# A change to a kernel

A Trainium2 kernel in raw Bass. Each change is traced through the code before it is run; then its result is given, and at the end why.

## The inputs

From the reference program:

~~~python
kernel_name = 'mk_gnn_preln_d4_gnn_r8_d1b5dc'
~~~

The reference program's inputs, by name, type and shape:

~~~text
x: float32 [384, 1024]
src: int32 [6144]
dst: int32 [6144]
edge_type_5: int32 [6144]
edge_type_8: int32 [6144]
edge_weight: float32 [6144]
L0_gnn_edge_type_weights: float32 [4]
L0_gnn_wq: float32 [1024, 1024]
L0_gnn_bq: float32 [1024]
L0_gnn_wk: float32 [1024, 1024]
L0_gnn_bk: float32 [1024]
L0_gnn_wv: float32 [1024, 1024]
L0_gnn_bv: float32 [1024]
L0_gnn_wiq: float32 [1024, 1024]
L0_gnn_biq: float32 [1024]
L0_gnn_wik: float32 [1024, 1024]
L0_gnn_bik: float32 [1024]
L0_gnn_wiv: float32 [1024, 1024]
L0_gnn_biv: float32 [1024]
L0_gnn_wo: float32 [1024, 1024]
L0_gnn_bo: float32 [1024]
L1_gnn_weight: float32 [8, 1024, 1024]
L1_gnn_root: float32 [1024, 1024]
L1_gnn_bias: float32 [1024]
L1_gnn_w_gate: float32 [2048, 1024]
L1_gnn_b_gate: float32 [1024]
L2_gnn_W_self0: float32 [1024, 1024]
L2_gnn_W_neigh0: float32 [1024, 1024]
L2_gnn_b0: float32 [1024]
L2_gnn_W_self1: float32 [1024, 1024]
L2_gnn_W_neigh1: float32 [1024, 1024]
L2_gnn_b1: float32 [1024]
L3_gnn_bias: float32 [1024]
~~~

## The kernel

This version passes the check below. Parts that the changes do not touch are left out, as marked.

~~~python
from contextlib import ExitStack
import concourse.bass as bass
from concourse import mybir
ALU = mybir.AluOpType
ACT = mybir.ActivationFunctionType
AX = mybir.AxisListType
F32 = mybir.dt.float32
F32R = mybir.dt.float32r
I32 = mybir.dt.int32
P = 128
RING = 4
EPS = 1e-5
MASKED = -1e30
def need(eng, sem, value):
    if not (isinstance(value, int) and value <= 0):
        eng.wait_ge(sem, value)
# ... lines 17 to 23 left out
def build(nc, x, src, dst, et5, et8, ew, etw, wq, bq, wk, bk, wv, bv, wiq, biq, wik, bik, wiv, biv,
          wo, bo, rel_w, root, bias1, w_gate, b_gate, w_self0, w_neigh0, b0, w_self1, w_neigh1, b1,
          bias3, out):
    N, D = x.shape
    E = src.shape[0]
    R = rel_w.shape[0]
    H = 16
    DH = D // H
    NT = N // P
    KT = D // P
# ... lines 34 to 42 left out
    with ctx:
        def sb(name, shape, dt, scope=ctx):
            return scope.enter_context(nc.sbuf_tensor(name, shape, dt))
        def sem(name):
            return ctx.enter_context(nc.semaphore(name))
        xres = sb("xres", [P, NT, D], F32)
        ident = sb("ident", [P, P], F32)
# ... lines 50 to 70 left out
        brow = sb("brow", [P, D], F32)
# ... lines 72 to 94 left out
            acts = sb("acts", [P, 4, 2, KT, N], F32R, scope)
        with ExitStack() as scope:
            sb("places_0_2", [P, 3, 2, KT, N], F32R, scope)
            pt = [sb(f"pt_{s}", [P, 2, NT, N], F32R, scope) for s in ("hi", "lo")]
# ... lines 99 to 107 left out
        v_f = xres[:, :, :].rearrange("p t d -> p (t d)")[:, 2 * NT * N:2 * NT * N + 2 * N].rearrange(
            "p (b n) -> p b n", b=2)
        sc_x = xres[:, :, :].rearrange("p t d -> p (t d)")[:, 0:2 * NT * N].rearrange(
            "p (b t n) -> p b t n", b=2, t=NT)
        sc = [sc_x[:, i, :, :] for i in range(2)] + [sc_more[:, i, :, :] for i in range(2)]
        y_t = brow[:, 0:2 * N].rearrange("p (b n) -> p b n", b=2)
        with ExitStack() as scope:
            h = sb("h", [P, NT, D], F32, scope)
            h_row = [sb(f"h_row_{s}", [P, NT, D], F32R, scope) for s in ("hi", "lo")]
            h_t = [sb(f"h_t_{s}", [P, KT, N], F32R, scope) for s in ("hi", "lo")]
# ... lines 118 to 132 left out
        ps = ctx.enter_context(nc.psum_tensor("ps", [P, 8, 512], F32))
        names = """x_in edges_in etw_in bcol_in brow_in out_stored
            rows_stored mask_based tables_zeroed weights_zeroed mask_in weight_in
# ... lines 136 to 142 left out
            v_cleared v_made v_turned v_hi v_lo
            scores_ready scores_read exp_ready sum_inverted
            probs_turned pt_hi pt_lo pv_done spread_made spread_read pair_made pair_hi pair_lo last_lo
# ... lines 146 to 148 left out
            mid_ready x_based x_done w3_hi w3_lo out_based out_psum out_done
            vec_chain pool_chain sum_ready half_ready planes_made inv_made held_vec held_pool""".split()
        S = {n: sem(n) for n in names}
# ... lines 152 to 173 left out
        FIRST = KT // 2
        TURNS = NT + KT - FIRST
# ... lines 176 to 185 left out
        def landed(eng, signals, c):
            for q in range(GROUP):
                need(eng, signals[q], 16 * ((c - q + GROUP - 1) // GROUP))
        def others(c):
            g = c // GROUP % (CHUNKS // GROUP)
# ... lines 191 to 197 stand in the diff
            i = place_of_mean(q, k)
            return mean_f[:, i, :] if i < 2 else sc_more[:, 0, 0, :]
        def mean_of(q, k, a):
# ... lines 201 to 206 left out
        def _(sp_):
            x_rows = x.rearrange("(t p) d -> p t d", p=P)
            for nt in range(NT):
                sp_.dma_start(xres[:, nt, :], x_rows[:, nt, :]).then_inc(x_part[nt], 16)
            def key_rows(s):
                need(sp_, S["rows_free"], s - RING + 1)
# ... lines 213 to 226 left out
            def load(t0, rows_of, n):
                def four(i4):
                    for s in range(RING):
# ... lines 230 to 232 left out
                        elif t0 >= T_WO + RING:
# ... lines 234 to 244 left out
            def load_in_pieces(g, of_tile, before):
                for j in range(KT):
                    before(g * KT + j)
                    need(sp_, S["tile_turned"], g * KT + j - RING + 1)
# ... lines 249 to 286 left out
            sp_.dma_start(mask[:, :, :], plane(mask_d, 0)).then_inc(S["mask_in"], 16)
# ... lines 288 to 292 left out
            sp_.wait_ge(S["probs_turned"], H * NT)
            sp_.wait_ge(S["pair_lo"], H // 2 - 2)
# ... lines 295 to 324 left out
        def _(pe):
            def turn_edges():
                pe.wait_ge(S["edge_rows"], 1)
                for f in range(4):
                    mm = pe.transpose(ps[:, 0, EC * f:EC * f + EC], e_row[:, f, :], ident[0:EC, 0:EC])
                mm.then_inc(S["edges_turned"], 1)
            def turn(y, source, f):
                need(pe, S["turn_lo"], y - 1)
                for nt in range(NT):
                    mm = pe.transpose(ps[:, 6 + y % 2, P * nt:P * nt + P],
                                      source[:, nt, P * f:P * f + P], ident[:, :])
                mm.then_inc(S["turned"], 1)
            def turn_tile(y, source, nt, blocks=FIRST):
                need(pe, S["turn_lo"], y - 1)
                for k in range(blocks):
                    mm = pe.transpose(ps[:, 6 + y % 2, P * k:P * k + P],
                                      source[:, nt, P * k:P * k + P], ident[:, :])
                mm.then_inc(S["turned"], 1)
            def turn_weight(g, j):
# ... lines 344 to 346 left out
                for k in range(KT):
                    mm = pe.transpose(ps[:, 4 - 2 * (j % 2) + k // 4, P * (k % 4):P * (k % 4) + P],
                                      raw[j % RING][:, P * k:P * k + P], ident[:, :])
                mm.then_inc(S["weight_turned"], 1)
            def column_tile(g, j, a, ready=None):
                pe.wait_ge(S["w_lo"], g * KT + (j + 1))
                i = 0
                for k in range(KT):
                    if ready:
                        ready(k)
                    for stationary, moving in ((whi, 0), (whi, 1), (wlo, 0)):
                        mm = pe.matmul(ps[:, j % 2, 0:N], stationary[j % RING][:, k, :],
                                       acts[:, a, moving, k, :], start=i == 0, stop=i == 3 * KT - 1)
                        i += 1
                mm.then_inc(S["w_used"], 1)
            pe.wait_ge(S["ident_made"], 2)
            for n, (nt, k0, k1) in enumerate(START):
# ... lines 364 to 366 left out
                for k in range(k0, k1):
                    mm = pe.transpose(ps[:, 2 + 2 * nt + k // 4, P * (k % 4):P * (k % 4) + P],
                                      h0[:, nt, P * k:P * k + P], ident[:, :])
# ... lines 370 to 372 left out
            pe.transpose(ps[:, 2, 0:7 * KT], b_in[:, :], ident[0:7 * KT, 0:7 * KT]).then_inc(S["bcol_made"], 1)
# ... lines 374 to 378 left out
            def eight_tiles(g, a, first=0, ready=None):
                for j in range(first, KT):
                    pe.wait_ge(S["out_lo"], g * KT + (j - 1 + O_CREDIT))
                    column_tile(g, j, a, ready if j == 0 else None)
            def turn_v(j):
                pe.wait_ge(S["v_made"], j + 1)
                need(pe, S["v_lo"], j - 1)
                for m in range(NT):
# ... lines 387 to 396 stand in the diff
                    pe.wait_ge(S["scores_read"], 2)
                for n, (a, c) in enumerate(((0, 0), (0, 1), (1, 0))):
                    for e in range(2):
                        d = slice(DH * e, DH * e + DH)
                        mm = pe.matmul(ps[:, score_bank(pair, nt) + e, 0:N],
                                       acts[d, 0, a, pair, P * nt:P * nt + P],
# ... lines 403 to 408 stand in the diff
                        turn_weight(g + 1, j + 3 - KT)
                    if j == KT - 2:
                        scores(0, 0)
                    if j == KT - 1:
                        scores(0, 1)
                        scores(0, 2)
                    if j < 2:
# ... lines 416 to 422 stand in the diff
            with pe.Fori(1, 3) as g:
                eight_tiles(g, 0)
# ... lines 425 to 440 stand in the diff
                    pe.wait_ge(S["spread_read"], pair)
                else:
                    pe.wait_ge(S["v_lo"], KT)
                for nt in range(NT):
                    mm = pe.transpose(ps[:, 7, P * nt:P * nt + P], rinv_cols[:, pair % 2, nt, :], ident[:, :])
                mm.then_inc(S["spread_made"], 1)
            def weigh_values(o):
# ... lines 448 to 450 left out
                elif e == 0:
                    pe.wait_ge(S["v_lo"], KT - 1)
                    pe.wait_ge(S["v_cleared"], 2)
                pe.wait_ge(S["pt_lo"], (o + 1) * NT)
                pe.wait_ge(v_staged[e], 16 * (pair + 1))
                n = 0
                for m in range(NT):
                    for a, c in ((0, 0), (0, 1), (1, 0)):
                        mm = pe.matmul(ps[:, 6, 0:N], v_st[:, e, a, m, :], pt[c][:, o % 2, m, :],
                                       start=e == 0 and n == 0, stop=e == 1 and n == 3 * NT - 1, skip_group_check=True)
                        n += 1
                mm.then_inc(S["pv_done"], 1)
# ... lines 463 to 472 stand in the diff
                turn_probs(e, 2)
                turn_probs(o, 0)
                spread_sums(pair)
                if o + 1 < H:
                    scores(pair + 1, 2)
                turn_probs(o, 1)
                turn_probs(o, 2)
                weigh_values(e)
            weigh_values(H - 1)
            pe.wait_ge(S["scores_read"], H * NT)
# ... lines 483 to 486 left out
            def turn_y(j):
                pe.wait_ge(S["y_evacuated"], j + 1)
                need(pe, S["y_added"], j - 1)
                for nt in range(NT):
                    mm = pe.transpose(ps[:, 6 + j % 2, P * nt:P * nt + P],
                                      y_t[:, j % 2, P * nt:P * nt + P], ident[:, :])
                mm.then_inc(S["y_turned"], 1)
            for j in range(KT):
                if j + 2 < KT:
                    turn_weight(6, j + 2)
                need(pe, S["y_evacuated"], j - 1)
                column_tile(6, j, 0, None if j else pair_ready)
# ... lines 499 to 571 left out
                pe.wait_ge(S["mean_lo"], q * KT + (k + 2))
            def counts_in(r, i):
                return lambda: pe.wait_ge(rel_in[i], 16 * (r // 2 + 1) if isinstance(r, int) else r * 8 + 16 - 8 * i)
# ... lines 575 to 583 stand in the diff
                for nt in range(NT):
                    if (nt, -1) in units:
                        unit(units[nt, -1])
                    pe.wait_ge(S["turn_lo"], y0 + nt + 1)
                    for k in range(FIRST):
                        pe.wait_ge(S["w_lo"], t0 + k + 1)
                        mm = row_tile(t0 + k, k % RING, h_t, k, nt, first=k == 0)
                        if nt == NT - 1:
                            mm.then_inc(S["w_used"], 1)
                        if (nt, k) in units:
                            unit(units[nt, k])
                        if nt == NT - 1 and k % 2 == 0:
                            pe.wait_ge(S["h_ready"], H_ALL[max(q - R + 1, 0) + 1])
                            turn(rest + FIRST + k // 2, source, FIRST + k // 2)
                for k in range(FIRST, KT):
                    if k == KT - 1:
                        pe.wait_ge(S["row_lo"], (q - R + 1) * NT + NT if q >= R else NT)
                        start_relation(q, edges, ready, lambda: pe.wait_ge(S["turn_lo"], rest + KT))
                    pe.wait_ge(S["turn_lo"], rest + k + 1)
                    row_block(t0 + k, k % RING, h_t, k)
                    if k + 2 < KT:
                        turn(rest + k + 2, source, k + 2)
            def relation(q, t0, edges, last, following=None, ready=None):
                for k in range(KT):
                    if k < KT - 1:
                        sum_edges(q, edges, k + 1)
                    elif not last:
# ... lines 611 to 641 left out
            for k in range(KT):
                row_block(T_GX + k, k % RING, h_t, k, first=k == 0,
                          bank_free=(lambda nt: pe.wait_ge(S["u_ready"], 2 * nt + 2)) if k == 0 else None)
                turn(Y_U + k, u, k)
            for k in range(FIRST):
# ... lines 647 to 658 left out
            node_by_node(T_GU + FIRST, [(T_GU + k, u_t, k, turned_u(k)) for k in range(FIRST, KT)],
# ... lines 660 to 672 left out
            for nt in range(NT):
                for a, w in ((0, 0), (0, 1), (1, 0)):
                    if w == 0:
                        pe.wait_ge(S["turn_lo" if a else "turn_hi"], Y_H3 + nt + 1)
                    for k in range(NT):
# ... lines 678 to 684 stand in the diff
        def _(act):
            for f, field in enumerate((src, dst, et8, et5)):
                act.dma_start(e_in[:, f, :], field.rearrange("(c p) -> c p", p=P)).then_inc(S["edges_in"], 16)
# ... lines 688 to 693 left out
            def norm_relu(n, nt, target, parts):
                act.wait_ge(S["shift_ready"], NT * n + nt + 1)
                for part in parts:
                    act.activation(target[:, nt, part], xres[:, nt, part], ACT.Relu, bias=shift[:, nt, :],
                                   scale=rstd[:, nt, :]).then_inc(S["h_ready"], 1)
            def turned_high(y, target):
                act.wait_ge(S["turned"], y + 1)
                act.activation(target, ps[:, 6 + y % 2, 0:N], ACT.Copy).then_inc(S["turn_hi"], 1)
            def tile_turned_high(y, nt, blocks=FIRST):
                act.wait_ge(S["turned"], y + 1)
                act.activation(h_t[0][:, 0:blocks, P * nt:P * nt + P],
                               ps[:, 6 + y % 2, 0:P * blocks].rearrange("p (k n) -> p k n", n=P), ACT.Copy)\
                   .then_inc(S["turn_hi"], 1)
            def norm_relu_0(nt, k0, k1):
                act.wait_ge(S["shift_ready"], nt + 1)
                act.activation(h0[:, nt, :].rearrange("p (f b i) -> p b f i", f=KT, b=4)[:, :, k0:k1],
                               xres[:, nt, :].rearrange("p (b f i) -> p b f i", f=KT, b=4)[:, :, k0:k1],
                               ACT.Relu, bias=shift[:, nt, :], scale=rstd[:, nt, :]).then_inc(S["h_ready"], 1)
            def start_high(n):
                nt, k0, k1 = START[n]
                act.wait_ge(S["start_turned"], n + 1)
                act.activation(acts[:, 0, 0, k0:k1, P * nt:P * nt + P], start_block(nt, k0, k1), ACT.Copy)\
                   .then_inc(S["start_hi"], 1)
            HALVES = [slice(0, HALF), slice(HALF, D)]
            def tile_high(g, j):
                act.wait_ge(S["tile_turned"], g * KT + (j + 1))
                act.wait_ge(S["w_used"], g * KT + (j + 1))
                act.activation(whi[j % RING][:, :, :].rearrange("p f (c o) -> p f c o", c=4), wt_tiles[j % 2],
                               ACT.Copy).then_inc(S["w_hi"], 1)
            def column_high(g, j):
# ... lines 724 to 726 left out
                act.activation(whi[j % RING][:, :, :],
                               ps[:, b:b + 2, :].rearrange("p b (k n) -> p (b k) n", n=P), ACT.Copy)\
                   .then_inc(S["w_hi"], 1)
            def row_high(t, slot, use):
                act.wait_ge(raw_in[slot], use)
                act.wait_ge(S["w_used"], t + 1)
                act.activation(whi_row[slot], raw[slot][:, :], ACT.Copy).then_inc(S["w_hi"], 1)
            def row_high_at(t):
                row_high(t, t % RING, use_of_slot(t // KT, t % KT))
# ... lines 736 to 753 left out
            act.activation(ones_r[:, :], same[:, 0, 0:P], ACT.Copy).then_inc(S["ones_made"], 1)
            act.wait_ge(S["bcol_made"], 1)
            act.activation(bcol[:, :], ps[:, 2, 0:7 * KT], ACT.Copy).then_inc(S["bcol_made"], 1)
# ... lines 757 to 762 left out
                                   bias=bcol[:, bass.ds(g * KT + j, 1)]).then_inc(S["out_hi"], 1)
            def v_high(j):
                act.wait_ge(S["v_turned"], j + 1)
# ... lines 766 to 771 stand in the diff
                               bias=nmax[:, o % 4, nt:nt + 1],
                               accum_out=rsum[:, o % 4, nt:nt + 1]).then_inc(S["exp_ready"], 1)
            def value_tiles(g):
                for j in range(KT):
                    if j == KT - 2:
                        act.activation(unread[:, 0:1], epsc[:, :], ACT.Exp)
                    if j + 2 < KT:
# ... lines 779 to 784 stand in the diff
                                   bias=bcol[:, g * KT + j:g * KT + j + 1]).then_inc(S["v_made"], 1)
# ... lines 786 to 819 stand in the diff
                if more:
                    exp(o + 2, 1)
                probs_high(o, 1)
                probs_high(o, 2)
                if more:
                    exp(e + 2, 2)
                    exp(o + 2, 2)
# ... lines 827 to 829 left out
            act.wait_ge(S["probs_turned"], H * NT)
            act.dma_start(xres[:, :, :], x.rearrange("(t p) d -> p t d", p=P)).then_inc(S["x_in"], 16)
            pair_high(H // 2 - 1)
            act.activation(unread[:, 1:2], epsc[:, :], ACT.Sqrt)
            for j in range(KT):
                if j + 2 < KT:
                    column_high(6, j + 2)
                else:
                    row_high_at(T_WO + j + 2)
                act.wait_ge(S["w_used"], T_WO + j + 1 + W_CREDIT)
                need(act, S["y_turned"], j - 1)
                act.activation(y_t[:, j % 2, :], ps[:, j % 2, 0:N], ACT.Identity,
                               bias=bcol[:, T_WO + j:T_WO + j + 1]).then_inc(S["y_evacuated"], 1)
            def bias_row(b, last_use, count):
                act.wait_ge(S[last_use], count)
                act.dma_start(brow[:, :], b.partition_broadcast(P)).then_inc(S["brow_in"], 16)
            def row_parts(n):
                for nt in range(NT):
                    act.wait_ge(S["h_ready"], H_ALL[n + 1])
                    if n == 1:
                        act.wait_ge(S["w_used"], T_S0 + W_CREDIT)
                    if n == 2:
                        act.wait_ge(S["agg_ready"], (KT + 1) * (R + 1))
                    act.activation(h_row[0][:, nt, :], h[:, nt, :], ACT.Copy).then_inc(S["row_hi"], 1)
            def mean_high(q, k):
                act.wait_ge(S["agg_read"], q * (KT + 1) + (k + 2))
# ... lines 856 to 866 stand in the diff
            def relation(q, t0, last, more=True):
                for k in range(KT):
                    if isinstance(t0, int):
                        if t0 + k + 2 < T_END:
                            row_high_at(t0 + k + 2)
# ... lines 872 to 879 left out
            def last_relation(q, t0, more):
                for k in range(KT - 1):
                    if k < KT - 2:
                        row_high_at(t0 + k + 2)
                    act.wait_ge(S["w_used"], t0 + (k - 1 + W_CREDIT))
                    mean_high(q, k + 1)
                if more:
                    row_high_at(t0 + KT)
# ... lines 888 to 894 left out
            row_high_at(T_ROOT + 2)
            norm_relu(1, 1, h, FIRST_HALF)
            row_high_at(T_ROOT + 3)
# ... lines 898 to 906 left out
            for k in range(KT):
                row_high_at(T_GX + k + 2)
                turned_high(Y_U + k, u_t[0][:, k, :])
# ... lines 910 to 912 left out
                elif k <= NT:
                    act.activation(tanh_u[:, k - 1, :], u[:, k - 1, :], ACT.Tanh).then_inc(S["u_tanh"], 1)
            for k in range(KT - 2):
                row_high_at(T_GU + k + 2)
# ... lines 917 to 919 left out
            row_high_at(T_S0)
            row_high_at(T_S0 + 1)
            tile_turned_high(Y_H2, 0)
            row_high_at(T_S0 + 2)
            norm_std(2, 1)
            row_high_at(T_S0 + 3)
# ... lines 926 to 941 left out
            row_high_at(T_S1 + 1)
            row_high_at(T_S1 + 2)
            tile_turned_high(Y_MID + 1, 1)
            mid_relu(2, 0)
            row_high_at(T_S1 + 3)
# ... lines 947 to 952 left out
            act.activation(w3[0][:, :, :], mask[:, :, :], ACT.Copy).then_inc(S["w3_hi"], 1)
# ... lines 954 to 966 left out
        def _(dve):
# ... lines 968 to 974 left out
            def half_stats(nt, f):
                dve.bn_stats(stats[:, nt, f, :], xres[:, nt, HALF * f:HALF * f + HALF]).then_inc(S["half_stats_made"], 1)
# ... lines 977 to 1002 left out
            dve.scalar_tensor_tensor(e_row[:, REL_KEY, :], e_in[:, 2, :], float(N * N), e_row[:, KEY, :],
                                     ALU.mult, ALU.add).then_inc(S["edge_rows"], 1)
# ... lines 1005 to 1008 left out
            def meet(n):
# ... lines 1010 to 1013 left out
                need(dve, S["met_made"], n - 1)
# ... lines 1015 to 1021 left out
            def turned_low(y, target, hi):
                dve.wait_ge(S["turn_hi"], y + 1)
                dve.tensor_tensor(target, ps[:, 6 + y % 2, 0:N], hi.bitcast(F32), ALU.subtract).then_inc(S["turn_lo"], 1)
            def tile_turned_low(y, nt, blocks=FIRST):
                dve.wait_ge(S["turn_hi"], y + 1)
                cols = slice(P * nt, P * nt + P)
                dve.tensor_tensor(h_t[1][:, 0:blocks, cols],
                                  ps[:, 6 + y % 2, 0:P * blocks].rearrange("p (k n) -> p k n", n=P),
                                  h_t[0][:, 0:blocks, cols].bitcast(F32), ALU.subtract).then_inc(S["turn_lo"], 1)
            def turn_tile(g, j):
                need(dve, S["w_lo"], g * KT + (j - 1))
                dve.wait_ge(raw_in[j % RING], use_in_pieces(g, j))
                dve.transpose(wt[j % 2], raw[j % RING][:, :]).then_inc(S["tile_turned"], 1)
            def tile_low(g, j):
                dve.wait_ge(S["w_hi"], g * KT + (j + 1))
                dve.tensor_tensor(wlo[j % RING][:, :, :].rearrange("p f (c o) -> p f c o", c=4), wt_tiles[j % 2],
                                  whi[j % RING][:, :, :].bitcast(F32).rearrange("p f (c o) -> p f c o", c=4),
                                  ALU.subtract).then_inc(S["w_lo"], 1)
            def column_low(g, j):
                dve.wait_ge(S["w_hi"], g * KT + (j + 1))
                b = 4 - 2 * (j % 2)
                dve.tensor_tensor(wlo[j % RING][:, :, :],
                                  ps[:, b:b + 2, :].rearrange("p b (k n) -> p (b k) n", n=P),
                                  whi[j % RING][:, :, :].bitcast(F32), ALU.subtract).then_inc(S["w_lo"], 1)
            def start_low(n):
                nt, k0, k1 = START[n]
                dve.wait_ge(S["start_hi"], n + 1)
                dve.tensor_tensor(acts[:, 0, 1, k0:k1, P * nt:P * nt + P], start_block(nt, k0, k1),
                                  acts[:, 0, 0, k0:k1, P * nt:P * nt + P].bitcast(F32), ALU.subtract)\
# ... lines 1051 to 1066 left out
            link(dve.tensor_tensor(sp[:, 5, :], sp[:, 0, :], sp[:, 4, :], ALU.add))
# ... lines 1068 to 1071 left out
            for nt in range(NT):
                block_of = mask[:, nt, P * nt:P * nt + P]
                dve.scalar_tensor_tensor(block_of, ident[:, :], sp[:, 5, 3:4], block_of, ALU.mult, ALU.add)\
# ... lines 1075 to 1077 left out
            def row_low(t, slot):
                dve.wait_ge(S["w_hi"], t + 1)
                dve.tensor_tensor(wlo_row[slot], raw[slot][:, :], whi_row[slot].bitcast(F32), ALU.subtract)\
                   .then_inc(S["w_lo"], 1)
            def eight_tiles(g, a):
                for j in range(KT):
# ... lines 1084 to 1088 left out
                    dve.scalar_tensor_tensor(acts[:, a, 1, j, :], ps[:, j % 2, 0:N], bcol[:, bass.ds(g * KT + j, 1)],
                                             acts[:, a, 0, j, :].bitcast(F32), ALU.add, ALU.subtract)\
                       .then_inc(S["out_lo"], 1)
            def v_low(j):
                dve.wait_ge(S["v_hi"], j + 1)
# ... lines 1094 to 1099 stand in the diff
                hold(dve)
                dve.tensor_tensor_reduce(sc[o % 4][:, nt, :], ps[:, score_bank(o // 2, nt) + o % 2, 0:N], mask[:, nt, :],
                                         -SCALE, 3e38, ALU.add, ALU.min, nmax[:, o % 4, nt:nt + 1])\
                   .then_inc(S["scores_read"], 1)
            def invert_sums(o):
                d0 = DH * (o % 2)
                dve.wait_ge(S["exp_ready"], 6 * (o // 2) + 5 + o % 2)
# ... lines 1107 to 1109 left out
            def value_tiles(g):
                for j in range(KT):
                    if j + 3 < KT:
                        turn_tile(g, j + 3)
                    if j + 2 < KT:
# ... lines 1115 to 1137 stand in the diff
                dve.tensor_tensor(o_f[:, pair, :], ps[:, 6, 0:N], o_f[:, pair, :], ALU.mult)\
                   .then_inc(S["pair_made"], 1)
            v_low(KT - 1)
            invert_sums(0)
            invert_sums(1)
# ... lines 1143 to 1154 stand in the diff
                    make_pair(pair - 1)
                probs_low(e, 2)
                probs_low(o, 0)
                if more:
                    score_max(e + 2, 2)
                probs_low(o, 1)
                if more:
                    score_max(o + 2, 2)
                probs_low(o, 2)
                if more:
                    invert_sums(e + 2)
                    invert_sums(o + 2)
            def last_pair_low(pair):
                dve.wait_ge(S["pair_hi"], pair + 1)
                dve.tensor_tensor(acts[:, 0, 1, pair, :], o_f[:, pair, :],
                                  acts[:, 0, 0, pair, :].bitcast(F32), ALU.subtract).then_inc(S["last_lo"], 1)
            last_pair_low(H // 2 - 2)
            make_pair(H // 2 - 1)
            last_pair_low(H // 2 - 1)
            def add_y(j):
                dve.wait_ge(S["y_turned"], j + 1)
                dve.tensor_tensor(xres[:, :, P * j:P * j + P], xres[:, :, P * j:P * j + P],
                                  ps[:, 6 + j % 2, 0:N].rearrange("p (t n) -> p t n", t=NT), ALU.add)\
# ... lines 1178 to 1191 left out
            def read_sums(q, k):
                dve.wait_ge(S["agg_ready"], q * (KT + 1) + (k + 2))
                need(dve, S["mean_lo"], q * KT + k)
                dve.tensor_tensor(sums_of(q, k), ps[:, 7 - k % 2, 0:N], inv[:, :], ALU.mult)\
                   .then_inc(S["agg_read"], 1)
            def read_counts(q):
                dve.wait_ge(S["agg_ready"], q * (KT + 1) + 1)
                need(dve, S["agg_read"], q * (KT + 1))
                dve.tensor_scalar(inv[:, :], ps[:, 6, 0:N], 1.0, None, ALU.max).then_inc(S["agg_read"], 1)
                dve.wait_ge(S["agg_read"], q * (KT + 1) + 1)
                dve.reciprocal(inv[:, :], inv[:, :]).then_inc(S["inv_made"], 1)
                dve.wait_ge(S["inv_made"], q + 1)
            def low_at(t):
# ... lines 1205 to 1213 stand in the diff
                read_sums(q, 0)
            def sum_weights(r, i, j):
                c = r * CHUNKS + j
# ... lines 1217 to 1239 left out
            def last_relation(q, t0, more):
                for k in range(KT - 1):
                    if k < KT - 2:
                        low_at(t0 + k + 2)
                    read_sums(q, k + 1)
                if more:
                    low_at(t0 + KT)
# ... lines 1247 to 1261 left out
            low_at(T_ROOT + 2)
            low_at(T_ROOT + 3)
# ... lines 1264 to 1271 left out
            def add_bias(n, t_last, target, done, tiles=range(NT)):
                for nt in tiles:
                    sum_of(n, t_last, nt)
                    for f in range(2):
                        half = slice(HALF * f, HALF * f + HALF)
                        dve.tensor_tensor(target[:, nt, half], ps[:, 2 * nt + f, :], brow[:, half], ALU.add)\
# ... lines 1278 to 1280 left out
            for k in range(KT):
                row_low(T_GX + k + 2, (k + 2) % RING)
                turned_low(Y_U + k, u_t[1][:, k, :], u_t[0][:, k, :])
            for k in range(KT - 2):
                low_at(T_GU + k + 2)
# ... lines 1286 to 1338 left out
            dve.wait_ge(S["x_based"], NT)
# ... lines 1340 to 1365 left out
            for nt in range(NT):
                dve.wait_ge(S["out_psum"], nt + 1)
                dve.wait_ge(S["out_based"], nt + 1)
                dve.tensor_tensor(u[:, nt, 0:N], u[:, nt, 0:N], ps[:, nt, 0:N], ALU.add).then_inc(S["out_done"], 1)
        @block.gpsimd
        def _(pool):
            link = Chain(pool, S["pool_chain"])
            pool.memset(ident[:, :], 0.0).then_inc(S["ident_made"], 1)
# ... lines 1374 to 1395 left out
            pool.tensor_tensor(wlo[0][:, :, :].rearrange("p f (c o) -> p f c o", c=4), wt_tiles[0],
                               whi[0][:, :, :].bitcast(F32).rearrange("p f (c o) -> p f c o", c=4),
                               ALU.subtract).then_inc(S["w_lo"], 1)
# ... lines 1399 to 1421 left out
            def add_counts(c):
# ... lines 1423 to 1428 left out
                pool.indirect_dma_start(count_d, bass.IndirectOffsetOnAxis(ap=cell[:, 1, c:c + 1], axis=0),
                                        met[:, 1, c:c + 1], None, compute_op=ALU.add)\
# ... lines 1431 to 1438 left out
            def pair_low(pair):
                pool.wait_ge(S["pair_hi"], pair + 1)
                pool.tensor_tensor(acts[:, 0, 1, pair, :], o_f[:, pair, :], acts[:, 0, 0, pair, :].bitcast(F32),
                                   ALU.subtract).then_inc(S["pair_lo"], 1)
# ... lines 1443 to 1446 left out
            def row_parts(n):
                for nt in range(NT):
                    pool.wait_ge(S["row_hi"], NT * n + nt + 1)
                    pool.tensor_tensor(h_row[1][:, nt, :], h[:, nt, :], h_row[0][:, nt, :].bitcast(F32), ALU.subtract)\
                        .then_inc(S["row_lo"], 1)
            def mean_low(q, k):
                pool.wait_ge(S["mean_hi"], q * KT + (k + 1))
                pool.tensor_tensor(mean_of(q, k, 1)[:, 0, :], sums_of(q, k), mean_of(q, k, 0)[:, 0, :].bitcast(F32),
                                   ALU.subtract).then_inc(S["mean_lo"], 1)
            def count_in(r, nt):
# ... lines 1457 to 1461 left out
                pool.tensor_tensor(total_r[:, nt, :], total_r[:, nt, :].bitcast(F32),
                                   rel_r[:, r % 2, nt, :].bitcast(F32), ALU.add).then_inc(S["total_made"], 1)
            def add_weights(c):
# ... lines 1465 to 1469 left out
                pool.indirect_dma_start(weight_d, bass.IndirectOffsetOnAxis(ap=cell[:, 2, c:c + 1], axis=0),
                                        weight_sum[:, c:c + 1], None, compute_op=ALU.add)\
                    .then_inc(weights_added[c % GROUP], 16)
            def sum_planes(q, counts):
                if q:
                    pool.wait_ge(S["agg_ready"], (q - 1) * (KT + 1) + 1)
                link(pool.tensor_tensor(planes[:, :], counts[:, 0, :].bitcast(F32), counts[:, 1, :].bitcast(F32), ALU.add))
                pool.tensor_tensor(planes[:, :], planes[:, :].bitcast(F32), counts[:, 2, :].bitcast(F32), ALU.add)\
                    .then_inc(S["planes_made"], 1)
            row_parts(0)
# ... lines 1480 to 1499 left out
            for nt in range(NT):
                link(pool.tensor_tensor(xres[:, nt, :], xres[:, nt, :], h[:, nt, :], ALU.add))
            pool.wait_ge(S["brow_in"], 16 * 2)
            for nt in range(NT):
                pool.wait_ge(S["u_tanh"], nt + 1)
                link(pool.tensor_tensor(tanh_u[:, nt, :], tanh_u[:, nt, :], h[:, nt, :], ALU.subtract))
                link(pool.tensor_tensor(h[:, nt, :], tanh_u[:, nt, :], brow[:, :], ALU.mult))
                pool.tensor_tensor(xres[:, nt, :], xres[:, nt, :], h[:, nt, :], ALU.add).then_inc(S["gate_sum"], 1)
            row_parts(1)
            for k in range(KT):
# ... lines 1510 to 1519 stand in the diff
                pool.tensor_tensor(u[:, nt, :], xres[:, nt, :], brow[:, :], ALU.add).then_inc(S["out_based"], 1)
_INS = ["x", "src", "dst", "edge_type_5", "edge_type_8", "edge_weight", "L0_gnn_edge_type_weights",
# ... lines 1522 to 1542 left out
~~~

## The check

Each version is built for the chip and then run in the instruction-level simulator with its race detector on. The run must end, and the outputs must be finite and agree with the reference within bounds. A version can fail by a data race, a semaphore race, a deadlock, NaN or inf, wrong values, a read of memory that it has not written, or a refusal by the build. The simulator fills memory that was never written with NaN and refuses most reads of bytes that still belong to an earlier tile.

## Change 1, to the kernel above

~~~diff
--- before.py
+++ after.py
@@ -191,7 +191,7 @@
             return slice(GROUP * P * g, GROUP * P * (g + 1)), slice(P * (GROUP - 1 - c % GROUP),
                                                                     P * (2 * GROUP - 1 - c % GROUP))
         def score_bank(pair, nt):
-            return 2 * (nt % 2) if pair else 4 - 2 * (nt % 2)
+            return ((4, 2, 4), (2, 0, 2), (0, 2, 0))[min(pair, 2)][nt]
         def place_of_mean(q, k):
             return k % 3 if isinstance(q, int) and q >= R else k % 2
         def sums_of(q, k):
@@ -387,10 +387,14 @@
                     mm = pe.transpose(ps[:, 6 + j % 2, P * m:P * m + P], v_f[:, j % 2, P * m:P * m + P], ident[:, :])
                 mm.then_inc(S["v_turned"], 1)
             def scores(pair, nt):
-                if pair > 1 or pair and nt:
+                if pair > 2 or pair and nt == NT - 1:
                     pe.wait_ge(S["scores_read"], 6 * pair + (0, -2, 2)[nt])
+                elif pair == 2:
+                    pe.wait_ge(S["scores_read"], 6 * pair)
+                elif pair and nt:
+                    pe.wait_ge(S["v_made"], KT)
                 elif pair:
-                    pe.wait_ge(S["v_made"], KT)
+                    pe.wait_ge(S["scores_read"], 4)
                 elif nt < 2:
                     pe.wait_ge(S["w_lo"], T_WO + 1 + nt)
                 else:
@@ -403,6 +407,21 @@
                                        acts[d, 1, c, pair, :], start=n == 0, stop=n == 2)
                         if n == 2:
                             mm.then_inc(S["scores_ready"], 1)
+            def turn_probs(o, m):
+                pe.wait_ge(S["exp_ready"], 6 * (o // 2) + 5 + o % 2 if o else 4)
+                if o == 0 and m < 2:
+                    pe.wait_ge(S["scores_read"], 6)
+                else:
+                    pe.wait_ge(S["pt_lo"], o * NT + m - 1)
+                for nt in range(NT):
+                    mm = pe.transpose(ps[:, 4 + (o * NT + m) % 2, P * nt:P * nt + P],
+                                      sc[o % 4][:, nt, P * m:P * m + P], ident[:, :])
+                mm.then_inc(S["probs_turned"], 1)
+            def first_probs(k):
+                if k == KT // 2:
+                    turn_probs(0, 0)
+                    turn_probs(0, 1)
+                    scores(1, 0)
             def value_tiles(g):
                 for j in range(KT):
                     if KT - 3 <= j < KT - 1:
@@ -416,7 +435,7 @@
                         pe.wait_ge(S["out_lo"], g * KT + (j - 1 + O_CREDIT))
                     else:
                         pe.wait_ge(S["v_made"], j - 1)
-                    column_tile(g, j, 3)
+                    column_tile(g, j, 3, first_probs if j == KT - 1 else None)
                     if j:
                         turn_v(j - 1)
             eight_tiles(0, 0, ready=turned_at)
@@ -425,16 +444,6 @@
             with pe.Fori(3, 5) as g:
                 eight_tiles(g, g - 2)
             value_tiles(5)
-            def turn_probs(o, m):
-                pe.wait_ge(S["exp_ready"], 6 * (o // 2) + 5 + o % 2)
-                if o == 0 and m < 2:
-                    pe.wait_ge(S["scores_read"], 6)
-                else:
-                    pe.wait_ge(S["pt_lo"], o * NT + m - 1)
-                for nt in range(NT):
-                    mm = pe.transpose(ps[:, 4 + (o * NT + m) % 2, P * nt:P * nt + P],
-                                      sc[o % 4][:, nt, P * m:P * m + P], ident[:, :])
-                mm.then_inc(S["probs_turned"], 1)
             def spread_sums(pair):
                 pe.wait_ge(S["sum_inverted"], 2 * pair + 2)
                 if pair:
@@ -463,10 +472,12 @@
             turn_v(KT - 1)
             for pair in range(H // 2):
                 e, o = 2 * pair, 2 * pair + 1
-                turn_probs(e, 0)
-                turn_probs(e, 1)
+                if pair:
+                    turn_probs(e, 0)
+                    turn_probs(e, 1)
+                if pair and o + 1 < H:
+                    scores(pair + 1, 0)
                 if o + 1 < H:
-                    scores(pair + 1, 0)
                     scores(pair + 1, 1)
                 if pair:
                     weigh_values(e - 1)
@@ -575,9 +586,7 @@
             def own_product(t0, y0, source, q, edges, ready, ahead):
                 h0 = H_ALL[max(q - R + 1, 0)]
                 rest = y0 + NT - FIRST
-                units = {(0, -1): 0, (1, -1): 1, (2, -1): 2}
-                if ahead:
-                    units = {(0, 1): 1, (1, 2): 2} if ahead == 1 else {(0, 1): 2}
+                units = ({(0, -1): 0, (0, 2): 1, (1, 2): 2}, {(0, 1): 1, (1, 2): 2}, {(0, 1): 2})[ahead]
                 def unit(nt):
                     pe.wait_ge(S["h_ready"], h0 + nt + 1)
                     turn_tile(y0 + nt, source, nt)
@@ -678,7 +687,7 @@
                         mm = pe.matmul(ps[:, nt, 0:N], h_t[a][:, k, P * nt:P * nt + P], w3[w][:, k, :],
                                        start=k == 0 and a == w, stop=k == NT - 1 and a == 1)
                 mm.then_inc(S["out_psum"], 1)
-                if nt == 0:
+                if nt == 1:
                     pe.wait_ge(S["h_ready"], H_ALL[3] + 3)
                     turn_tile(Y_H3 + 2, h, 2, NT)
         @block.scalar
@@ -766,6 +775,11 @@
                 act.activation(v_rows[:, 0, :, P * j:P * j + P],
                                ps[:, 6 + j % 2, 0:N].rearrange("p (t d) -> p t d", t=NT), ACT.Copy)\
                    .then_inc(S["v_hi"], 1)
+            def probs_high(o, m):
+                need(act, S["pv_done"], o - 1)
+                act.wait_ge(S["probs_turned"], o * NT + (m + 1))
+                act.activation(pt[0][:, o % 2, m, :], ps[:, 4 + (o * NT + m) % 2, 0:N], ACT.Copy)\
+                   .then_inc(S["pt_hi"], 1)
             def exp(o, nt):
                 act.wait_ge(S["scores_read"], 6 * (o // 2) + 2 * nt + o % 2 + 1)
                 act.activation(sc[o % 4][:, nt, :], sc[o % 4][:, nt, :], ACT.Exp, scale=-1.0,
@@ -779,6 +793,12 @@
                         tile_high(g, j + 2)
                     if KT - 3 <= j < KT - 1:
                         column_high(g + 1, j + 3 - KT)
+                    if j == KT - 2:
+                        exp(0, 0)
+                        exp(1, 0)
+                    if j == KT - 1:
+                        probs_high(0, 0)
+                        probs_high(0, 1)
                     act.wait_ge(S["w_used"], g * KT + (j + 1 + W_CREDIT))
                     need(act, S["v_turned"], j - 1)
                     act.activation(v_f[:, j % 2, :], ps[:, j % 2, 0:N], ACT.Identity,
@@ -786,34 +806,34 @@
                     if j:
                         v_high(j - 1)
                     if j == KT - 2:
-                        for nt in range(NT):
-                            exp(0, nt)
-                            exp(1, nt)
+                        exp(0, 1)
+                        exp(0, 2)
+                        exp(1, 1)
+                        exp(1, 2)
             with act.Fori(0, 3) as g:
                 eight_tiles(g, g + 1)
             with act.Fori(3, 5) as g:
                 eight_tiles(g, g - 3)
             value_tiles(5)
-            def probs_high(o, m):
-                need(act, S["pv_done"], o - 1)
-                act.wait_ge(S["probs_turned"], o * NT + (m + 1))
-                act.activation(pt[0][:, o % 2, m, :], ps[:, 4 + (o * NT + m) % 2, 0:N], ACT.Copy)\
-                   .then_inc(S["pt_hi"], 1)
             def read_spread(pair):
                 act.wait_ge(S["spread_made"], pair + 1)
                 act.activation(o_f[:, pair, :], ps[:, 7, 0:N], ACT.Copy).then_inc(S["spread_read"], 1)
             def pair_high(pair):
                 act.wait_ge(S["pair_made"], pair + 1)
                 act.activation(acts[:, 0, 0, pair, :], o_f[:, pair, :], ACT.Copy).then_inc(S["pair_hi"], 1)
+            exp(2, 0)
+            exp(3, 0)
             v_high(KT - 1)
             for pair in range(H // 2):
                 e, o = 2 * pair, 2 * pair + 1
                 more = o + 1 < H
-                probs_high(e, 0)
-                probs_high(e, 1)
-                if more:
+                if pair:
+                    probs_high(e, 0)
+                    probs_high(e, 1)
+                if pair and more:
                     exp(e + 2, 0)
                     exp(o + 2, 0)
+                if more:
                     exp(e + 2, 1)
                 probs_high(e, 2)
                 probs_high(o, 0)
@@ -856,11 +876,14 @@
                 act.activation(mean_of(q, k, 0)[:, 0, :], sums_of(q, k), ACT.Copy).then_inc(S["mean_hi"], 1)
             def own_product(n, t0, q):
                 rest = (Y_H1, Y_H2, Y_MID)[n] + NT - FIRST
-                for k in range(FIRST, KT):
+                for k in range(FIRST, FIRST + 2):
                     turned_high(rest + k, h_t[0][:, k, :])
                     row_high_at(t0 + k)
-                    if k == FIRST + 1:
-                        row_parts(n)
+                row_high_at(t0 + FIRST + 2)
+                row_high_at(t0 + FIRST + 3)
+                row_parts(n)
+                turned_high(rest + FIRST + 2, h_t[0][:, FIRST + 2, :])
+                turned_high(rest + FIRST + 3, h_t[0][:, FIRST + 3, :])
                 row_high_at(t0 + KT)
                 row_high_at(t0 + KT + 1)
                 mean_high(q, 0)
@@ -1094,6 +1117,10 @@
                 dve.tensor_tensor(v_rows[:, 1, :, P * j:P * j + P],
                                   ps[:, 6 + j % 2, 0:N].rearrange("p (t d) -> p t d", t=NT),
                                   v_rows[:, 0, :, P * j:P * j + P].bitcast(F32), ALU.subtract).then_inc(S["v_lo"], 1)
+            def probs_low(o, m):
+                dve.wait_ge(S["pt_hi"], o * NT + (m + 1))
+                dve.tensor_tensor(pt[1][:, o % 2, m, :], ps[:, 4 + (o * NT + m) % 2, 0:N],
+                                  pt[0][:, o % 2, m, :].bitcast(F32), ALU.subtract).then_inc(S["pt_lo"], 1)
             def score_max(o, nt):
                 dve.wait_ge(S["scores_ready"], 6 * (o // 2) + 2 * nt + o % 2 + 1)
                 need(dve, S["probs_turned"], (o - 3) * NT)
@@ -1115,23 +1142,26 @@
                         tile_low(g, j + 2)
                     if KT - 3 <= j < KT - 1:
                         column_low(g + 1, j + 3 - KT)
+                    if j == KT - 2:
+                        dve.wait_ge(S["mask_in"], 16)
+                        score_max(0, 0)
+                        score_max(1, 0)
                     for n in range(2):
                         meet(2 * (g * KT + j) + n)
+                    if j == KT - 1:
+                        probs_low(0, 0)
+                        probs_low(0, 1)
+                        score_max(2, 0)
+                        score_max(3, 0)
                     if j:
                         v_low(j - 1)
-                    if j == KT - 3:
-                        dve.wait_ge(S["mask_in"], 16)
                     if j == KT - 2:
-                        for nt in range(NT):
+                        for nt in range(1, NT):
                             score_max(0, nt)
                             score_max(1, nt)
             for g in range(5):
                 eight_tiles(g, g + 1 if g < 3 else g - 3)
             value_tiles(5)
-            def probs_low(o, m):
-                dve.wait_ge(S["pt_hi"], o * NT + (m + 1))
-                dve.tensor_tensor(pt[1][:, o % 2, m, :], ps[:, 4 + (o * NT + m) % 2, 0:N],
-                                  pt[0][:, o % 2, m, :].bitcast(F32), ALU.subtract).then_inc(S["pt_lo"], 1)
             def make_pair(pair):
                 dve.wait_ge(S["spread_read"], pair + 1)
                 dve.wait_ge(S["pv_done"], 2 * pair + 2)
@@ -1143,12 +1173,14 @@
             for pair in range(H // 2):
                 e, o = 2 * pair, 2 * pair + 1
                 more = o + 1 < H
-                if more:
+                if pair and more:
                     score_max(e + 2, 0)
                     score_max(o + 2, 0)
+                if more:
                     score_max(e + 2, 1)
-                probs_low(e, 0)
-                probs_low(e, 1)
+                if pair:
+                    probs_low(e, 0)
+                    probs_low(e, 1)
                 if more:
                     score_max(o + 2, 1)
                 if pair:
@@ -1205,9 +1237,13 @@
                 row_low(t, t % RING)
             def own_product(n, t0, q):
                 rest = (Y_H1, Y_H2, Y_MID)[n] + NT - FIRST
-                for k in range(FIRST, KT):
+                for k in range(FIRST, FIRST + 2):
                     turned_low(rest + k, h_t[1][:, k, :], h_t[0][:, k, :])
                     low_at(t0 + k)
+                low_at(t0 + FIRST + 2)
+                low_at(t0 + FIRST + 3)
+                turned_low(rest + FIRST + 2, h_t[1][:, FIRST + 2, :], h_t[0][:, FIRST + 2, :])
+                turned_low(rest + FIRST + 3, h_t[1][:, FIRST + 3, :], h_t[0][:, FIRST + 3, :])
                 low_at(t0 + KT)
                 low_at(t0 + KT + 1)
                 read_counts(q)
@@ -1510,10 +1546,11 @@
                 mean_low(R, k)
             row_parts(2)
             pool.wait_ge(S["brow_in"], 16 * 4)
-            for nt in range(NT):
-                pool.tensor_tensor(xres[:, nt, :], xres[:, nt, :], brow[:, :], ALU.add).then_inc(S["x_based"], 1)
             for k in range(KT):
                 mean_low(R + 1, k)
+                if 1 <= k <= NT:
+                    pool.tensor_tensor(xres[:, k - 1, :], xres[:, k - 1, :], brow[:, :], ALU.add)\
+                        .then_inc(S["x_based"], 1)
             pool.wait_ge(S["brow_in"], 16 * 5)
             for nt in range(NT):
                 pool.wait_ge(S["x_done"], 2 * nt + 2)
~~~

### Trace

**1. Hunks in order.**
- `score_bank`: pair 1 moves to banks 2, 0, 2 (each plus e). Pair 0 keeps 4, 2, 4, and later pairs keep 0, 2, 0.
- `scores`: new waits on `scores_read` and `v_made` for pairs 1 and 2.
- PE `turn_probs` moves up, and o = 0 now waits for `exp_ready` 4. `first_probs` runs `turn_probs(0, 0)`, `turn_probs(0, 1)` and `scores(1, 0)` inside `column_tile(5, 7, 3)` before k = 4. PE's pair 0 drops those calls.
- `own_product` on PE, ACT and DVE: units and turned tiles are reordered. The last transpose into `turn_tile(Y_H3 + 2)` moves from nt 0 to nt 1.
- ACT: exps are split, `probs_high(0, 0)` and `(0, 1)` move into trip j = 7, and `exp(2, 0)`, `exp(3, 0)` follow the value tiles.
- DVE: early `score_max`, `probs_low(0, 0)` and `(0, 1)`, and `score_max(2, 0)`, `(3, 0)` move into trips 6 and 7.
- Pool: the `x_based` adds are spread through `mean_low(R + 1, k)`.

The pairing of 6 reads per two heads gives NT = 3, so N = 384. `use 0:7 * KT` and `h // 4` banks with D = 1024 (H = 16, DH = 64) give KT = 8.

**2. Score banks.** Does every reuse wait for the previous reader?
- DVE's `scores_read` counts for pair 0 are 1, 2 (nt 0), 3, 4 (nt 1) and 5, 6 (nt 2).
- `scores(1, 0)` takes banks 2, 3, last read at 4, and it waits for 4.
- `scores(1, 1)` takes banks 0, 1, evacuated by the value activations, and it waits for `v_made` 8.
- `scores(1, 2)` takes 2, 3 again and waits for 8, which is `score_max(3, 0)`.
- `scores(2, 0)` and `(2, 1)` wait for 12, all of pair 1. `scores(2, 2)` waits for 14.
- `scores(3, 1)` waits for 16, the end of pair 2's nt 1 in bank 2.

The banks are ordered.

**3. Exp order.** `exp_ready` now counts exp(0,0)=1, exp(1,0)=2, exp(0,1)=3, exp(0,2)=4, exp(1,1)=5, exp(1,2)=6. The conditional parses as `(… ) if o else 4`, so head 0 needs exactly 4. Head 1 needs 6. Head 2 needs 11, where pair 1 runs (2,0), (3,0), (2,1), (3,1), (2,2) as 7 to 11. `invert_sums(0)` waits for 5 and head 0 was complete at 4. Only ACT increments this semaphore in the printed lines, and ScalarE is a strict FIFO. The counts hold.

**4. Is there a cycle around trips 6 and 7?**
- PE at j = 6 issues `scores(0, 0)` after `w_lo` 49, which is `column_low(6, 0)` from DVE's j = 5.
- DVE then does `score_max(0, 0)`, `(1, 0)`. ACT's exp(0,0), exp(1,0) need 1 and 2, then v_f tile 6 needs column tile 6, which PE runs without needing them.
- `turn_v(5)` lets `v_high(5)` and `v_low(5)` go, and DVE reads the rest of pair 0 from `scores(0, 1)` and `scores(0, 2)`, which PE issues at the start of j = 7.
- PE's wait before column tile 7 is `v_made` 6. At k = 4 it waits for `exp_ready` 4 and `scores_read` 6, both reachable before ACT's own wait on column tile 7.
- ACT's `probs_high(0, 0)` waits for `probs_turned` 1, and DVE's `probs_low(0, 0)` for `pt_hi` 1.

No cycle appears in the printed lines.

**5. PSUM in `first_probs`.** Column tile 7 accumulates in bank 1. The transposes write banks 4 and 5, freed by `scores_read` 6, and `scores(1, 0)` writes 2 and 3. The Trainium skill's PSUM page says `first_mm` clears bits only in its own bank's written quadrants, so bank 1's partial sum survives the interruption.

**6. SBUF under the early probabilities.** Where does `pt` live? `acts` is `[P, 4, 2, KT, N]` in one scope. The next scope begins with `sb("places_0_2", [P, 3, 2, KT, N], …)`, which covers places 0 to 2, and then `pt = [sb(f"pt_{s}", [P, 2, NT, N], …) for s in ("hi", "lo")]`. So `pt` starts on place 3. Place 3 spans 16N words: the high plane's k = 0..7 at 0..8N and the low plane's k = 0..7 at 8N..16N. In bytes N is 1536, so no rounding shifts the blocks. `pt[0]` takes 6N words, at 0..6N, and `pt[1]` takes 6N..12N.

Place 3 is exactly what column tile 7 is reading: `column_tile(g, j, 3, first_probs …)` reads `acts[:, a, moving, k, :]` with a = 3. Formerly all `pt` writes followed `value_tiles(5)`.

**7. High writes.** `probs_high(0, 0)` writes words 0..N, the high plane's k = 0. `probs_high(0, 1)` writes N..2N, which is k = 1. Both follow `probs_turned` 1 or 2, incremented by transposes issued after the matmuls of k = 0..3. The TensorE page says MATMULs complete in program order, so those reads are over. This part closes.

**8. Low writes.** `probs_low(0, 0)` writes `pt[1][:, 0, 0, :]`, words 6N..7N of place 3, which is `acts[:, 3, 0, 6, :]`. `probs_low(0, 1)` writes 7N..8N, which is `acts[:, 3, 0, 7, :]`. PE reads those two as moving operands with whi and wlo at k = 6 and k = 7, after `first_probs` returns.

What holds DVE back? Its waits in trip 7 are those of earlier work (the meets, whose hidden waits precede this point) and `pt_hi` 1 and 2. `pt_hi` 1 follows only `probs_turned` 1, reached before PE issues k = 4. `probs_high` in trip 7 stands before ACT's `w_used` wait for column tile 7, so it carries no order from that tile's end. The printed path gives none between PE's k = 6, 7 reads and DVE's overwrite.

After the transposes PE still has `scores(1, 0)`, six matmuls, and then the matmuls of k = 4 and 5 before it reaches k = 6, while ACT makes one copy and DVE one subtraction. The write can well arrive first, which would also spoil value column 7.

**9. `sc_more` and `score_max(2, 0)`.** This write also moves ahead of the column tile's end. The lines that place `sc_more` are left out, so nothing is concluded.

**10. Remaining places.**
- `own_product`: PE's turns for k = 6 and 7 come after row blocks 4 and 5, whose `turn_lo` is supplied before ACT and DVE take rows t0 + 6, t0 + 7. Those rows wait on tiles that the node loop has finished, subject to `W_CREDIT`, which is left out.
- Ahead = 0 units: tile 1 is turned at (0, 2), before trip 1 waits for it.
- `Y_H3 + 2` is turned after nt 1 and needed only at nt 2.
- Pool: the x_based adds follow the same `brow_in` wait and still total NT. Whether DVE can wait on them before supplying a mean is in left-out lines.

**11. Weighing.** Bank and count changes are sound where printed. The overlap of `pt_lo` with high blocks 6 and 7 of `acts` place 3 has no ordering on any schedule, so a race report is expected first, ahead of wrong values. The residual doubt is a left-out tensor that displaces `acts` inside its scope, or a hidden wait in `meet`.

Verdict before the run: it fails with a data race (chance of passing: 10 in 100).

### Result

The version read memory that it had not written, or went out of bounds.

~~~text
RuntimeError: Attempt to read data for sbuf tensor acts (id: 54) accessed memory that's potentially conflicting with
  - pt_lo (line 45, 
~~~

## Trying a fix

Step 8 found this fault. The refused tensor is `acts`, the tensor now on its bytes is `pt_lo`, and the 45 of "line 45" belongs to `pt_lo`; the message is cut there. `first_probs` stops after k = 0..3, so all four early copies must lie on high blocks 0..3. Interleaving both parts of `pt` per m supplies that without delaying a copy.

~~~diff
--- before.py
+++ after.py
@@ -96,5 +96,6 @@
         with ExitStack() as scope:
             sb("places_0_2", [P, 3, 2, KT, N], F32R, scope)
-            pt = [sb(f"pt_{s}", [P, 2, NT, N], F32R, scope) for s in ("hi", "lo")]
+            pt_both = sb("pt_both", [P, 2, NT, 2, N], F32R, scope)
+            pt = [pt_both[:, :, :, c, :] for c in range(2)]
             rinv_cols = sb("rinv_cols", [P, 2, NT, P], F32, scope)
             sb("rest_of_place_3", [P, 2 * KT * N - 4 * NT * N - 2 * NT * P], F32, scope)
~~~

Head 0's tiles m = 0 and 1 now fill words 0..4N of place 3, whose matmul reads precede `probs_turned` 1. Words from 4N on are written only after column tile 7. The total stays 12N words, and each indexed row stays contiguous. The risks are a left-out use of `pt` that needs a whole tensor, and the place of `sc_more`, which `score_max(2, 0)` also writes early. Neither is visible, so passing is likely but not sure. Chance of passing: 73 in 100.

The patched version passed the check.

The run confirms that the new placing passes this check; it was not run on a chip. The patch cures the fault by moving the early copies onto blocks already read. It adds no wait and gives up no overlap of change 1. "must lie on high blocks 0..3" is too strong: `((whi, 0), (whi, 1), (wlo, 0))` shows that low blocks 0..3 had been read too.

## Why change 1 failed

The rule that decides is the one the message shows: most reads through one tensor of bytes that another tensor has taken are refused, a matmul's operands among them. In the passing kernel every `turn_probs` stood after `value_tiles(5)`, so `probs_turned` followed the last matmul of column tile 7, and no write of `pt` could come before that tile's reads.

A chip could be harmed too: engines synchronise only through semaphores, and no printed one holds DVE's write back from PE's read (not run).

The trace in hindsight. Steps 6 to 8 reach the right bytes; the recount agrees. Step 11 picks the wrong class: "so a race report is expected first". It expected a race report and did not weigh the simulator's check on which tensor holds the bytes that are read. Step 8 had already said that "The write can well arrive first", with a PE read of the old tensor still to come. That order is a refused read, not only an unordered pair.

Step 1 also printed `h // 4` and `use 0:7 * KT` as if quoted; the code has `k // 4` and `ps[:, 2, 0:7 * KT]`. KT = 8 is better founded on `acts[:, 0, 0, pair, :]` with `H // 2` pairs. Step 9 left `sc_more` open; the patched version still issues `score_max(2, 0)` in trip 7 and passed.

To carry over. When a write is moved ahead of the last reads of a scoped buffer whose bytes it reuses, lay the new writer's tensor over the old one in words and compare with the blocks still to be read. If a later read of the old name can meet bytes written under a new name, weigh the refused read beside the race; here, for a matmul's operand, the refused read came first.
